# Pipelined transformer block with null-key self-attention, cross-attention and feed-forward

A Trainium2 kernel in raw Bass, and a series of changes to it. Each change is traced through the code, then its result is given.

The kernel runs 16 batches of 256 tokens through self-attention with null keys, cross-attention to a context and a merged feed-forward product. Each engine has its own queue, and iteration i mixes self-attention of batch i with cross-attention of batch i - 1, the feed-forward of batch i - 2 and projections for batch i + 2. The tensor engine writes eight PSUM banks: `psS`, `psT`, `psJ` and one bank `psY_bank` that holds the two `psY` slices and `psH`. Its helper `take` remembers, per bank name, which semaphore value says that the last product has been read, and waits for it before the next write. The vector and scalar engines copy products out, and counting semaphores that are raised once per step order all the queues.

## The inputs

The reference program's inputs, by name, type and shape:

~~~text
x: float32 [16, 256, 128]
ctx_1024: float32 [16, 64, 128]
L0_attn_gamma: float32 [128]
L0_attn_w_q: float32 [128, 1024]
L0_attn_w_kv: float32 [128, 2048]
L0_attn_null_kv: float32 [16, 4, 64]
L0_attn_q_scale: float32 [64]
L0_attn_k_scale: float32 [64]
L0_attn_w_out: float32 [1024, 128]
L0_xattn_wq: float32 [16, 8, 8]
L0_xattn_bq: float32 [16, 8]
L0_xattn_wk: float32 [16, 8, 8]
L0_xattn_bk: float32 [16, 8]
L0_xattn_wv: float32 [16, 8, 8]
L0_xattn_bv: float32 [16, 8]
L0_xattn_wo: float32 [128, 128]
L0_xattn_bo: float32 [128]
L0_ffn_W1: float32 [8, 512, 128]
L0_ffn_b1: float32 [8, 512]
L0_ffn_W2: float32 [8, 128, 512]
L0_ffn_b2: float32 [8, 128]
~~~

## The kernel

This version passes the check below. Parts that the changes do not touch are left out, as marked.

~~~python
import math
from contextlib import ExitStack
import numpy as np
import concourse.bass as bass
from concourse import mybir
F32 = mybir.dt.float32
F32R = mybir.dt.float32r
ALU = mybir.AluOpType
ACT = mybir.ActivationFunctionType
AX = mybir.AxisListType
P = 128
NB, SEQ = 16, 256
NT = SEQ // P
H, DH = 16, 64
HP = H // 2
HD = H * DH
NULLS = 2
NN = H * NULLS
CTX = 64
XH, XD = 16, 8
XHALF = 8
GROUPS = 8
INTER = 512
OC = INTER // P
EPS = 1e-5
ATTN_SCALE = 8.0
SEED_SCALE = 65536.0
MASKED = 1e30
QK_CHUNKS = 8
V_CHUNKS = 8
QK_DVE, QK_ACT = (), (0, 1, 2, 3, 4, 5, 6, 7)
V_DVE, V_ACT = (2,), (0, 1, 3, 4, 5, 6, 7)
PT_DVE, PT_ACT = (0, 2, 6, 8, 10), (1, 3, 4, 5, 7, 9, 11)
PC = 12
TILE_PC = (4, 8)
XC = 4
def slopes():
    start = 2.0 ** (-2.0 ** (-(math.log2(H) - 3.0)))
    return np.array([start * start ** i for i in range(H)], dtype=np.float32)
class Steps:
    def __init__(self, sem):
        self.sem, self.n = sem, 0
    def mark(self, ins):
        ins.then_inc(self.sem, 1)
        self.n += 1
    def value(self):
        return self.n
    def wait(self, eng):
        eng.wait_ge(self.sem, self.value())
def chunks_to(chunks, n, c):
    return len(chunks) * n + sum(k <= c for k in chunks)
def score_heads(t, c):
    n = 4 if t == 0 else 2
    return [2 * (n * (c // 2) + j) + c % 2 for j in range(n)]
def score_bank(t, c):
    return ((0 if t == 0 else TILE_PC[0]) + c) % 3
def need(eng, sem, value):
    if not (isinstance(value, int) and value <= 0):
        eng.wait_ge(sem, value)
def program(nc, x, ctxT, gamma, w_q, w_kv, wqT, wvT, wout, nk, nvT, q_scale, k_scale,
            xwq, xwk, xwv, xbq, xbk, xbv, xwoT, xbo, w1b, w2T, b2, ident_in, dist_in, nullbias_in,
            hmask_in, hmask2_in, out):
    with ExitStack() as ctx:
        def sb(name, shape, dt=F32):
            return ctx.enter_context(nc.sbuf_tensor(name, shape, dt))
        def sem(name):
            return ctx.enter_context(nc.semaphore(name))
        psS = [ctx.enter_context(nc.psum_tensor(f"psS{k}", [P, 512], F32)) for k in range(3)]
        psT = [ctx.enter_context(nc.psum_tensor(f"psT{k}", [P, 512], F32)) for k in range(2)]
        psJ = [ctx.enter_context(nc.psum_tensor(f"psJ{k}", [P, 512], F32)) for k in range(2)]
        psY_bank = ctx.enter_context(nc.psum_tensor("psY", [P, 512], F32))
        psY = [psY_bank[:, P * t:P * (t + 1)] for t in range(NT)]
        psH = psY_bank[:, SEQ:2 * SEQ]
        ident = sb("ident", [P, P])
        alibi = sb("alibi", [P, H, SEQ])
        nullbias = sb("nullbias", [P, NT, NN])
        xwide = sb("xwide", [P, XH // 4, 2, 32])
        hmask2 = sb("hmask2", [P, XHALF])
        gam = sb("gam", [P, 1])
        qks2 = sb("qks2", [P, 2])
        kscale = sb("kscale", [P, 1])
        wqk_hi = sb("wqk_hi", [P, 2 * HD], F32R)
        wqk_lo = sb("wqk_lo", [P, 2 * HD], F32R)
        wn_hi = sb("wn_hi", [P, NN], F32R)
        wn_lo = sb("wn_lo", [P, NN], F32R)
        m_hi = sb("m_hi", [P, H * P], F32R)
        m_lo = sb("m_lo", [P, H * P], F32R)
        null_v = sb("null_v", [NN, P])
        nkst = sb("nkst", [NN, 8])
        nkT = sb("nkT", [P, NN])
        xw = sb("xw", [P, 3, P])
# ... lines 92 to 99 left out
        w12raw = sb("w12raw", [P, 2, P])
        w12 = sb("w12", [P, 2, P])
        xin = sb("xin", [P, NT, P])
        xn = sb("xn", [P, NT, P])
        xnT_hi = [sb(f"xnT_hi{k}", [P, SEQ], F32R) for k in range(2)]
        xnT_lo = [sb(f"xnT_lo{k}", [P, SEQ], F32R) for k in range(2)]
        qk = [[sb(f"qk{k}_{t}", [P, 2 * HD]) for t in range(NT)] for k in range(2)]
        sq = sb("sq", [P, 2 * HD])
# ... lines 108 to 115 left out
        nullmin = sb("nullmin", [P, NT, H])
        qT = sb("qT", [P, HP, SEQ])
        kT = sb("kT", [P, HP, SEQ])
        val = sb("val", [P, NT, H * P])
        xres = sb("xres", [P, NT, P])
# ... lines 121 to 131 left out
        x1b = sb("x1b", [P, NT, P])
        x1T = sb("x1T", [P, SEQ])
        xqT = sb("xqT", [P, SEQ])
        kexp = sb("kexp", [P, XHALF, CTX])
        vexp = [sb(f"vexp{k}", [P, XH // 4, 2, 32]) for k in range(2)]
# ... lines 137 to 148 left out
        LN = ("ln1", "ln2", "ln3", "ln4")
# ... lines 150 to 268 left out
        def schedule(iteration):
            for i in range(NB):
                iteration(i, i % 2 == 1, (i - 1) // 2)
        def stages(i):
            return i + 3 < NB, i + 2 < NB, i + 1 < NB, i >= 1, i >= 2, 1 <= i < NB - 1
# ... lines 274 to 306 left out
            def ffn_load(g):
                sp.dma_start(w1s[:], w1_dram[:, g]).then_inc(ffn_loaded, 16)
                sp.dma_start(w2s[:], w2_dram[:, g]).then_inc(ffn_loaded, 16)
                sp.dma_start(b2s[:], b2[g]).then_inc(ffn_loaded, 16)
# ... lines 311 to 337 left out
        def _(pe):
            read = {}
            def take(bank, read_by, value):
                if bank in read:
                    need(pe, *read[bank])
                read[bank] = (read_by, value)
            def split_product(dst, hi, lo, whi, wlo):
                pe.matmul(dst, hi, whi, start=True, stop=False)
                pe.matmul(dst, hi, wlo, start=False, stop=False)
                return pe.matmul(dst, lo, whi, start=False, stop=True)
            def turn_null_keys():
                pe.wait_ge(nkrow_ready, 1)
                take('T0', nkT_copied, 1)
                pe.transpose(psT[0][:, 0:NN], nkrow, ident[0:NN, 0:NN]).then_inc(nkT_ready, 1)
            def merged_nulls():
                pe.wait_ge(h_loaded, 16 * 2)
# ... lines 354 to 389 left out
            def xn_turn(n):
# ... lines 391 to 394 left out
                mm.then_inc(xnT_ready, 1)
            def project_qk(n, c):
                if c == 0:
                    pe.wait_ge(xnT_split, n + 1)
                if isinstance(n, int) and n == 0 and c < 4:
                    pe.wait_ge(wsplit_ready, c + 1)
                t, j = c // 4, c % 4
                if c in QK_ACT:
                    take(f'J{c % 2}', qk_copied_act, chunks_to(QK_ACT, n, c))
                else:
                    take(f'J{c % 2}', qk_copied_dve, chunks_to(QK_DVE, n, c))
                tok, col = slice(P * t, P * (t + 1)), slice(512 * j, 512 * (j + 1))
                split_product(psJ[c % 2][:], xnT_hi[n % 2][:, tok], xnT_lo[n % 2][:, tok],
                              wqk_hi[:, col], wqk_lo[:, col]).then_inc(qk_ready, 1)
            def project_nulls(n):
                if isinstance(n, int) and n == 0:
                    pe.wait_ge(wn_split, 1)
                take('J0', nullraw_copied, n + 1)
                for t in range(NT):
                    tok = slice(P * t, P * (t + 1))
# ... lines 415 to 417 left out
            def project_v(n, c):
                t, j = c // 4, c % 4
                if isinstance(n, int) and n == 0 and c < 4:
                    pe.wait_ge(m_split, 2 * (c // 2) + 2)
                if c in V_ACT:
                    take(f'J{c % 2}', v_copied_act, chunks_to(V_ACT, n, c))
                else:
                    take(f'J{c % 2}', v_copied_dve, chunks_to(V_DVE, n, c))
                tok, col = slice(P * t, P * (t + 1)), slice(512 * j, 512 * (j + 1))
                split_product(psJ[c % 2][:], xnT_hi[n % 2][:, tok], xnT_lo[n % 2][:, tok],
                              m_hi[:, col], m_lo[:, col]).then_inc(v_ready, 1)
            def turn_qk(n, c):
                t, half, isk = c // 4, (c // 2) % 2, c % 2
                if half == 0:
                    pe.wait_ge(qk_normed, 2 * NT * n + 2 * t + isk + 1)
                take(f'S{isk}', kT_copied if isk else qT_copied, 2 * NT * n + c // 2 + 1)
                for j in range(4):
                    col = HD * isk + P * (4 * half + j)
                    mm = pe.transpose(psS[isk][:, P * j:P * (j + 1)], qk[n % 2][t][:, col:col + P], ident[:])
                mm.then_inc(qkT_ready, 1)
            def scores(b, t, pair):
                heads, keys = (4, P) if t == 0 else (2, SEQ)
                half = pair if t == 0 else pair // 2
                pe.wait_ge(qT_copied, 2 * NT * b + 2 * t + half + 1)
                pe.wait_ge(kT_copied, 2 * NT * b + 2 * t + half + 1)
                two = (2 * pair, 2 * pair + 1)
                for c in two:
                    before = 4 * c if t == 0 else H + 2 * c
                    take(f'S{score_bank(t, c)}', scores_masked, NT * H * b + before + heads)
                for j in range(heads):
                    for c in two:
                        h = score_heads(t, c)[j]
                        r = slice(DH * (h % 2), DH * (h % 2) + DH)
                        mm = pe.matmul(psS[score_bank(t, c)][:, keys * j:keys * (j + 1)],
                                       qT[r, h // 2, P * t:P * (t + 1)], kT[r, h // 2, 0:keys], start=True, stop=True)
                        if j == heads - 1:
                            mm.then_inc(scores_ready, 1)
            def evacuated(b, c):
                if c in PT_DVE:
                    pe.wait_ge(pT_copied_dve, chunks_to(PT_DVE, b, c))
                else:
                    pe.wait_ge(pT_copied_act, chunks_to(PT_ACT, b, c))
            def turn_probs(b, c):
                t, first = (0, 0) if c < TILE_PC[0] else (1, TILE_PC[0])
                pe.wait_ge(probs_normed, PC * b + c + 1)
                if c in PT_DVE:
                    take(f'T{c % 2}', pT_copied_dve, chunks_to(PT_DVE, b, c))
                else:
                    take(f'T{c % 2}', pT_copied_act, chunks_to(PT_ACT, b, c))
                for j in range(4):
                    blk = 4 * (c - first) + j
                    h, kt = blk // (t + 1), blk % (t + 1)
                    mm = pe.transpose(psT[c % 2][:, P * j:P * (j + 1)], pr[t][:, h, P * kt:P * (kt + 1)], ident[:])
                mm.then_inc(probsT_ready, 1)
            def weigh_values(b, c):
                t, first = (0, 0) if c < TILE_PC[0] else (1, TILE_PC[0])
                if c == 0:
                    need(pe, h2_added, b - 1)
                last = c if c < TILE_PC[0] else V_CHUNKS - 1
                pe.wait_ge(v_copied_dve, chunks_to(V_DVE, b, last))
                pe.wait_ge(v_copied_act, chunks_to(V_ACT, b, last))
                if c == TILE_PC[0]:
                    pe.wait_ge(y_added, NT * b + 1)
                evacuated(b, c)
                for j in range(4):
                    blk = 4 * (c - first) + j
                    h, kt = blk // (t + 1), blk % (t + 1)
                    mm = pe.matmul(psY[t], pT[c % 4][:, P * j:P * (j + 1)], val[:, kt, P * h:P * (h + 1)],
                                   start=(blk == 0), stop=False)
                mm.then_inc(pv_done, 1)
            def turn_nulls(b, t):
                pe.wait_ge(pnn_ready, NT * b + t + 1)
                take('J1', pnT_copied, NT * b + t + 1)
                pe.transpose(psJ[1][0:NN, 0:P], pnn[:, t, :], ident[:]).then_inc(nullT_ready, 1)
            def weigh_nulls(b, t):
                pe.wait_ge(pnT_copied, NT * b + t + 1)
                pe.matmul(psY[t], pnT[:, t, :], null_v[:], start=False, stop=True).then_inc(y_ready, 1)
            def x1_turn(b):
                pe.wait_ge(x1_ready, b + 1)
                take('T0', x1T_copied, b + 1)
                for t in range(NT):
                    mm = pe.transpose(psT[0][:, P * t:P * (t + 1)], x1[:, t, :], ident[:])
                mm.then_inc(x1T_ready, 1)
            def cross_q(b):
                pe.wait_ge(x1T_copied, b + 1)
                take('T1', xqT_copied, b + 1)
                pe.matmul(psT[1][:, 0:SEQ], xw[:, 0, :], x1T[:], start=True, stop=True).then_inc(xqT_ready, 1)
            def cross_scores(b, t):
                if t == 0:
                    pe.wait_ge(xqT_copied, b + 1)
                    pe.wait_ge(kexp_ready, b + 1)
                for half in range(2):
                    take(f'S{half}', xs_sub, XC * b + 2 * t + half + 1)
                tok = slice(P * t, P * (t + 1))
                for half in range(2):
                    r = slice(DH * half, DH * (half + 1))
                    pe.matmul(psS[half][:], xqT[r, tok], kexp[r, :, :].rearrange("p h k -> p (h k)"),
                              start=True, stop=True).then_inc(xscores_ready, 1)
            def merge_ffn(g):
                pe.wait_ge(ffn_loaded, 48 * (g + 1))
                take('J0', w12raw_copied, 2 * g + 2)
                for c in range(OC):
                    mm = pe.matmul(psJ[0][:, 0:P + 1], w2s[:, c, :], w1s[:, c, :], start=(c == 0), stop=(c == OC - 1))
                mm.then_inc(w12raw_ready, 1)
            def turn_ffn(g):
                pe.wait_ge(w12raw_copied, 2 * g + 2)
                take('J1', w12_copied, g + 1)
                for k in range(2):
                    mm = pe.transpose(psJ[1][:, P * k:P * (k + 1)], w12raw[:, k, :], ident[:])
                mm.then_inc(w12_ready, 1)
            def turn_cross_probs(b, k):
                t, half = k // 2, k % 2
                pe.wait_ge(xprobs_normed, NT * b + t + 1)
                take(f'T{half}', xpT_copied, XC * b + k + 1)
                for j in range(4):
                    p = 4 * half + j
                    mm = pe.transpose(psT[half][:, P * j:P * (j + 1)],
                                      xp[t][:, 2 * p:2 * p + 2, :].rearrange("p h k -> p (h k)"), ident[:])
                mm.then_inc(xprobsT_ready, 1)
            def weigh_cross_values(b, t):
                if t == 0:
                    pe.wait_ge(vexp_ready, b + 1)
                    take('S2', y2_added, b + 1)
                pe.wait_ge(xpT_copied, XC * b + 2 * t + 2)
                for r in range(2):
                    for j in range(XH // 4):
                        mm = pe.matmul(psS[2][32 * j:32 * (j + 1), SEQ + P * t:SEQ + P * (t + 1)], vexp[b % 2][:, j, r, :],
                                       xpT[j // 2][:, P * (2 * (j % 2) + r):P * (2 * (j % 2) + r + 1)],
                                       start=(r == 0), stop=(r == 1))
                mm.then_inc(xpv_done, 1)
            def merge_cross_heads(b):
                pe.wait_ge(xoT_copied, b + 1)
                for t in range(NT):
                    mm = pe.matmul(psS[2][:, P * t:P * (t + 1)], xoT[:, P * t:P * (t + 1)], xwo[:],
                                   start=True, stop=True)
                mm.then_inc(y2_ready, 1)
            def x2_turn(b):
                pe.wait_ge(x2_ready, b + 1)
                take('T0', x2T_copied, b + 1)
                for t in range(NT):
                    mm = pe.transpose(psT[0][:, P * t:P * (t + 1)], x2[:, t, :], ident[:])
                mm.then_inc(x2T_ready, 1)
            def feed_forward(b, g):
                pe.wait_ge(x2T_copied, b + 1)
                pe.wait_ge(w12_copied, g + 1)
                take('H', h2_added, b + 1)
                for t in range(NT):
                    mm = pe.matmul(psH[:, P * t:P * (t + 1)], x2T[:, P * t:P * (t + 1)], w12[:, 0, :],
                                   start=True, stop=True)
                mm.then_inc(h2_ready, 1)
            pe.wait_ge(c_loaded, 16 * 2)
            xn_turn(0)
            for c in range(4):
                project_qk(0, c)
            for c in range(4, QK_CHUNKS):
                project_qk(0, c)
            turn_null_keys()
            merged_values(0)
            merged_values(1)
            merged_nulls()
            merged_values(2)
            merged_values(3)
            null_values()
            project_nulls(0)
            for c in range(8):
                turn_qk(0, c)
            def iteration(i, w, g):
                d, f, a, c, e, p = stages(i)
                if i == 0:
                    xn_turn(1)
                scores(i, 0, 0)
                if c:
                    x1_turn(i - 1)
                project_v(i, 0)
                scores(i, 0, 1)
                if c:
                    cross_q(i - 1)
                if i == 0:
                    project_qk(1, 0)
                    project_qk(1, 1)
                project_v(i, 1)
                scores(i, 1, 0)
                if e:
                    x2_turn(i - 2)
                project_v(i, 2)
                scores(i, 1, 1)
                if e:
                    feed_forward(i - 2, (i - 2) // 2)
                project_v(i, 3)
                turn_probs(i, 0)
                turn_probs(i, 1)
                project_v(i, 4)
                scores(i, 1, 2)
                turn_nulls(i, 0)
                weigh_values(i, 0)
                turn_probs(i, 2)
                project_v(i, 5)
                weigh_values(i, 1)
                scores(i, 1, 3)
                turn_probs(i, 3)
                weigh_values(i, 2)
                weigh_values(i, 3)
                weigh_nulls(i, 0)
                if c:
                    cross_scores(i - 1, 0)
                project_v(i, 6)
                project_v(i, 7)
                if i == 0:
                    for k in range(2, QK_CHUNKS):
                        project_qk(1, k)
                    project_nulls(1)
                    context_kv()
                if f:
                    xn_turn(i + 2)
                if c:
                    cross_scores(i - 1, 1)
                turn_probs(i, 4)
                turn_probs(i, 5)
                turn_nulls(i, 1)
                if f:
                    project_qk(i + 2, 0)
                for k in range(4, PC):
                    weigh_values(i, k)
                    if k + 2 < PC:
                        turn_probs(i, k + 2)
                    if w and k == 5:
                        merge_ffn(g)
                    if a and k in (5, 7):
                        turn_qk(i + 1, k - 5)
                        turn_qk(i + 1, k - 4)
                    if f and k == 6:
                        project_qk(i + 2, 1)
                    if w and k == 7:
                        turn_ffn(g)
                    if f and k == 8:
                        project_qk(i + 2, 2)
                    if f and k == 9:
                        project_qk(i + 2, 3)
                    if f and k == 10:
                        project_qk(i + 2, 4)
                weigh_nulls(i, 1)
                if c:
                    turn_cross_probs(i - 1, 0)
                    turn_cross_probs(i - 1, 1)
                if f:
                    project_qk(i + 2, 5)
                if a:
                    turn_qk(i + 1, 4)
                    turn_qk(i + 1, 5)
                if c:
                    weigh_cross_values(i - 1, 0)
                    turn_cross_probs(i - 1, 2)
                    turn_cross_probs(i - 1, 3)
                if a:
                    turn_qk(i + 1, 6)
                    turn_qk(i + 1, 7)
                if f:
                    project_qk(i + 2, 6)
                if c:
                    weigh_cross_values(i - 1, 1)
                if f:
                    project_qk(i + 2, 7)
                if c:
                    merge_cross_heads(i - 1)
# ... lines 682 to 701 left out
        def _(dve):
# ... lines 703 to 708 left out
            def ln_begin(name, src, tiles, count):
                for t in tiles:
                    steps.mark(dve.bn_stats(st[name][:, t, :], src[:, t, :]))
                wait_apart(dve_step, steps.value())
                for t in tiles:
                    steps.mark(dve.bn_aggr(mv[name][:, t, :], st[name][:, t, :]))
                steps.wait(dve)
                a, z = tiles[0], tiles[-1] + 1
                dve.tensor_scalar(ve[name][:, a:z], mv[name][:, a:z, 1], EPS, None, ALU.add).then_inc(var_ready[name], 1)
# ... lines 718 to 734 left out
            def scale_rows():
                dve.wait_ge(s_loaded, 16 * 4)
                dve.scalar_tensor_tensor(out=kscale[:], in0=qks2[:, 0:1], scalar=-ATTN_SCALE * SEED_SCALE,
                                         in1=qks2[:, 1:2], op0=ALU.mult, op1=ALU.mult).then_inc(kscale_ready, 1)
# ... lines 739 to 783 left out
            def copy_null_v():
                dve.wait_ge(nullv_ready, 1)
                dve.tensor_copy(null_v[:], psT[0][0:NN, 0:P]).then_inc(nullv_copied, 1)
            def ln1_begin(n):
                dve.wait_ge(xin_loaded, 16 * (n + 1))
                ln_begin("ln1", xin, (0, 1), n + 1)
            def ln1_end(n):
                ln_end("ln1", xin, xn, (0, 1), n + 1).then_inc(xn_ready, 1)
# ... lines 792 to 803 left out
            def floor_squares(t):
                steps.wait(dve)
                dve.tensor_scalar(ssq[:, t, :], ssq[:, t, :], 1e-24, None, ALU.max).then_inc(ssq_ready, 1)
# ... lines 807 to 822 left out
            def copy_qk(n, c):
                t, j = c // 4, c % 4
                dve.wait_ge(qk_ready, QK_CHUNKS * n + c + 1)
                dve.tensor_copy(qk[n % 2][t][:, 512 * j:512 * (j + 1)], psJ[c % 2][:]).then_inc(qk_copied_dve, 1)
            def copy_v(n, c):
                dve.wait_ge(v_ready, V_CHUNKS * n + c + 1)
                dve.tensor_copy(val[:, c // 4, 512 * (c % 4):512 * (c % 4) + 512], psJ[c % 2][:]).then_inc(v_copied_dve, 1)
# ... lines 830 to 834 left out
            def mask_scores(b, t, chunks):
                keys = P if t == 0 else SEQ
                for c in chunks:
                    wait_apart(scores_ready, PC * b + (0 if t == 0 else TILE_PC[0]) + c + 1)
                    for j, h in enumerate(score_heads(t, c)):
                        dve.tensor_tensor_reduce(pr[t][:, h, :], psS[score_bank(t, c)][:, keys * j:keys * (j + 1)],
                                                 alibi[:, h, SEQ - keys:SEQ], 1.0, nullmin[:, t, h:h + 1],
                                                 ALU.add, ALU.min, nmin[:, t, h:h + 1]).then_inc(scores_masked, 1)
            def null_shift(b, t):
                dve.wait_ge(scores_masked, NT * H * b + H * (t + 1))
                dve.tensor_tensor(nulld[:, t, :].rearrange("p (h n) -> p h n", n=NULLS),
                                  nmin[:, t, :].unsqueeze(2).broadcast_to([P, H, NULLS]),
                                  nullneg[:, t, :].rearrange("p (h n) -> p h n", n=NULLS),
                                  ALU.subtract).then_inc(nulld_ready, 1)
            def denominators(b, t):
                dve.wait_ge(pn_ready, NT * b + t + 1)
                steps.mark(dve.tensor_reduce(den[:, t, :], dparts[:, t], AX.X, ALU.add))
                steps.wait(dve)
                dve.reciprocal(rden[:, t, :], den[:, t, :]).then_inc(rden_ready, 1)
                dve.wait_ge(rden_ready, NT * b + t + 1)
                dve.tensor_tensor(pnn[:, t, :].rearrange("p (h n) -> p h n", n=NULLS), dparts[:, t, :, 1:1 + NULLS],
                                  rden[:, t, :].unsqueeze(2).broadcast_to([P, H, NULLS]),
                                  ALU.mult).then_inc(pnn_ready, 1)
            def copy_pT(b, c):
                dve.wait_ge(probsT_ready, PC * b + c + 1)
                need(dve, pv_done, PC * b + c - 3)
                if c < 2:
                    need(dve, xpv_done, NT * (b - 1))
                dve.tensor_copy(pT[c % 4][:], psT[c % 2][:]).then_inc(pT_copied_dve, 1)
            def add_y(b, t):
                dve.wait_ge(y_ready, NT * b + t + 1)
# ... lines 866 to 868 left out
            def ln2_begin(b):
                dve.wait_ge(y_added, NT * (b + 1))
                ln_begin("ln2", r1, (0, 1), b + 1)
            def ln2_end(b):
                need(dve, x1b_ready, b)
                ln_end("ln2", r1, x1, (0, 1), b + 1).then_inc(x1_ready, 1)
            def shape_of_pairs():
# ... lines 876 to 881 left out
            def cross_shift(b, k):
                t, half = k // 2, k % 2
                hs = slice(8 * half, 8 * half + 8)
                dve.wait_ge(xscores_ready, XC * b + k + 1)
                s = psS[half][:].rearrange("p (h k) -> p h k", h=8)
                steps.mark(dve.tensor_reduce(xmax[:, t, hs], s, AX.X, ALU.max))
                steps.wait(dve)
                dve.tensor_tensor(xp[t][:, hs, :], s, xmax[:, t, hs].unsqueeze(2).broadcast_to([P, 8, CTX]),
                                  ALU.subtract).then_inc(xs_sub, 1)
            def cross_denominators(b, t):
                dve.wait_ge(xexp_done, NT * b + t + 1)
                steps.mark(dve.tensor_reduce(xden[:, t, :], xp[t][:], AX.X, ALU.add))
                steps.wait(dve)
                dve.reciprocal(xrden[:, t, :], xden[:, t, :]).then_inc(xrden_ready, 1)
            def add_y2(b):
                dve.wait_ge(y2_ready, b + 1)
                dve.wait_ge(x1b_ready, b + 1)
                dve.tensor_tensor(r2[:], psS[2][:, 0:SEQ].rearrange("p (t d) -> p t d", t=NT), x1b[:],
                                  ALU.add).then_inc(y2_added, 1)
            def ln3_begin(b):
                dve.wait_ge(y2_added, b + 1)
                ln_begin("ln3", r2, (0, 1), b + 1)
            def ln3_end(b):
                ln_end("ln3", r2, x2, (0, 1), b + 1).then_inc(x2_ready, 1)
            def add_h2(b):
                dve.wait_ge(h2_ready, b + 1)
                dve.wait_ge(x2b_ready, b + 1)
                dve.tensor_tensor(r3[:], psH.rearrange("p (t d) -> p t d", t=NT), x2b[:],
                                  ALU.add).then_inc(h2_added, 1)
                dve.wait_ge(h2_added, b + 1)
                ln_begin("ln4", r3, (0, 1), b + 1)
            def ln4_end(b):
                need(dve, stored, 16 * b)
                ln_end("ln4", r3, x3, (0, 1), b + 1).then_inc(x3_ready, 1)
            ln1_begin(0)
            ln1_end(0)
            split_wqk(0)
            split_xnT(0)
            split_wqk(1)
            split_wqk(2)
            split_wqk(3)
            null_squares()
            norm_null_keys()
            sum_squares(0, 0, 0)
            split_m(0)
            sum_squares(0, 0, 1)
# ... lines 928 to 949 left out
            def iteration(i, w, g):
# ... lines 951 to 955 left out
                if p:
                    sum_squares(i + 1, 1, 0)
                need(dve, probsT_ready, PC * (i - 1) + TILE_PC[0])
                mask_scores(i, 0, (0, 1))
                if p:
                    sum_squares(i + 1, 1, 1)
                    floor_squares(1)
                if e:
                    ln3_begin(i - 2)
                mask_scores(i, 0, (2, 3))
                null_shift(i, 0)
                if e:
                    ln3_end(i - 2)
                if p:
                    norms(i + 1, 1)
                if i == 0:
                    ln1_begin(2)
                    ln1_end(2)
                need(dve, probsT_ready, PC * i)
                for k in range(8):
                    mask_scores(i, 1, (k,))
                    if k == 1:
                        denominators(i, 0)
                    if k == 2:
                        copy_v(i, 2)
                    if k == 3:
                        if e:
                            add_h2(i - 2)
                        copy_pT(i, 0)
                    if k == 5:
                        copy_pT(i, 2)
                null_shift(i, 1)
                denominators(i, 1)
                if e:
                    ln4_end(i - 2)
                if c:
                    cross_shift(i - 1, 0)
                    cross_shift(i - 1, 1)
                if i == 0:
                    sum_squares(1, 0, 0)
                    sum_squares(1, 0, 1)
                    floor_squares(0)
                    sum_squares(1, 1, 0)
                    norms(1, 0)
                    sum_squares(1, 1, 1)
                    floor_squares(1)
                    norms(1, 1)
                if f:
                    split_xnT(i + 2)
                if c:
                    cross_shift(i - 1, 2)
                add_y(i, 0)
                if c:
# ... lines 1009 to 1049 left out
            cross_denominators(b, 1)
            add_h2(b - 1)
            ln4_end(b - 1)
            dve.wait_ge(x3_ready, b)
            add_y2(b)
            ln3_begin(b)
            ln3_end(b)
            add_h2(b)
            ln4_end(b)
        @block.scalar
        def _(act):
            steps = Steps(act_step)
            act.preload_act_table_set("natural_log_exp_and_others")
            def rsqrt_seed(v, tmp, res, scale):
                steps.mark(act.activation(tmp, v, ACT.Ln, scale=scale))
                steps.wait(act)
                return act.activation(res, tmp, ACT.Exp, scale=-0.5)
            def ln_seed(name, tiles, count):
                act.wait_ge(var_ready[name], count)
                a, z = tiles[0], tiles[-1] + 1
                rsqrt_seed(ve[name][:, a:z], lv[name][:, a:z], sd[name][:, a:z], 1.0).then_inc(seed_ready[name], 1)
            def null_keys_seed():
                act.wait_ge(nkssq_ready, 1)
                rsqrt_seed(nkst[:, 1:2], nkst[:, 2:3], nkst[:, 3:4], SEED_SCALE).then_inc(nkseed_ready, 1)
# ... lines 1074 to 1077 left out
            def copy_nkT():
                act.wait_ge(nkT_ready, 1)
                act.activation(nkT[:], psT[0][:, 0:NN], ACT.Copy).then_inc(nkT_copied, 1)
            def context_kv():
                act.wait_ge(g_loaded, 16 * 14)
# ... lines 1083 to 1090 left out
            def copy_qk(n, c):
                t, j = c // 4, c % 4
                act.wait_ge(qk_ready, QK_CHUNKS * n + c + 1)
                act.activation(qk[n % 2][t][:, 512 * j:512 * (j + 1)], psJ[c % 2][:], ACT.Copy).then_inc(qk_copied_act, 1)
            def square_qk(n, t, half):
                act.wait_ge(qk_copied_act, chunks_to(QK_ACT, n, 4 * t + 2 * half + 1))
                act.wait_ge(qk_copied_dve, chunks_to(QK_DVE, n, 4 * t + 2 * half + 1))
                if half == 0:
                    need(act, ssq_ready, NT * n + t)
                col = slice(HD * half, HD * (half + 1))
                act.activation(sq[:, col], qk[n % 2][t][:, col], ACT.Square).then_inc(qk_squared, 1)
            def qk_seed(n, t):
                act.wait_ge(ssq_ready, NT * n + t + 1)
                rsqrt_seed(ssq[:, t, :], lnq[:, t, :], seedq[:, t, :], SEED_SCALE).then_inc(qkseed_ready, 1)
# ... lines 1105 to 1109 left out
            def copy_v(n, c):
                act.wait_ge(v_ready, V_CHUNKS * n + c + 1)
                act.activation(val[:, c // 4, 512 * (c % 4):512 * (c % 4) + 512], psJ[c % 2][:],
                               ACT.Copy).then_inc(v_copied_act, 1)
# ... lines 1114 to 1119 left out
            def exponentials(b, t, chunks):
                for c in chunks:
                    for j, h in enumerate(score_heads(t, c)):
                        act.wait_ge(scores_masked, NT * H * b + H * t + len(score_heads(t, c)) * c + j + 1)
                        act.activation(pr[t][:, h, :], pr[t][:, h, :], ACT.Exp, bias=nmin[:, t, h:h + 1], scale=-1.0,
                                       accum_out=dparts[:, t, h, 0:1]).then_inc(exp_done, 1)
            def null_exponentials(b, t):
                act.wait_ge(nulld_ready, NT * b + t + 1)
                act.activation(dparts[:, t, :, 1:1 + NULLS], nulld[:, t, :].rearrange("p (h n) -> p h n", n=NULLS),
                               ACT.Exp).then_inc(pn_ready, 1)
            def copy_pnT(b, t):
                act.wait_ge(nullT_ready, NT * b + t + 1)
                act.activation(pnT[:, t, :], psJ[1][0:NN, 0:P], ACT.Copy).then_inc(pnT_copied, 1)
            def copy_pT(b, c):
                act.wait_ge(probsT_ready, PC * b + c + 1)
                need(act, pv_done, PC * b + c - 3)
                if c < 2:
                    need(act, xpv_done, NT * (b - 1))
                act.activation(pT[c % 4][:], psT[c % 2][:], ACT.Copy).then_inc(pT_copied_act, 1)
            def copy_x1T(b):
                act.wait_ge(x1T_ready, b + 1)
                act.activation(x1T[:], psT[0][:, 0:SEQ], ACT.Copy).then_inc(x1T_copied, 1)
            def copy_xqT(b):
                act.wait_ge(xqT_ready, b + 1)
                act.activation(xqT[:], psT[1][:, 0:SEQ], ACT.Identity, bias=xb[:, 0:1]).then_inc(xqT_copied, 1)
            def cross_exponentials(b, t):
                act.wait_ge(xs_sub, XC * b + 2 * (t + 1))
                act.activation(xp[t][:], xp[t][:], ACT.Exp, scale=float(XD) ** -0.5).then_inc(xexp_done, 1)
            def copy_xoT(b):
                act.wait_ge(xpv_done, NT * (b + 1))
                act.activation(xoT[:], psS[2][:, SEQ:2 * SEQ], ACT.Identity, bias=xb[:, 2:3]).then_inc(xoT_copied, 1)
            def copy_w12raw(g):
                act.wait_ge(w12raw_ready, g + 1)
# ... lines 1153 to 1155 left out
            def copy_w12(g):
                act.wait_ge(w12_ready, g + 1)
                act.activation(w12[:].rearrange("p a d -> p (a d)"), psJ[1][:, 0:2 * P], ACT.Copy).then_inc(w12_copied, 1)
            def copy_xpT(b, k):
                act.wait_ge(xprobsT_ready, XC * b + k + 1)
                need(act, xpv_done, NT * b + k // 2)
                act.wait_ge(pv_done, min(PC * (b + 2), PC * NB))
                act.activation(xpT[k % 2][:], psT[k % 2][:], ACT.Copy).then_inc(xpT_copied, 1)
            def copy_x2T(b):
                act.wait_ge(x2T_ready, b + 1)
                act.activation(x2T[:], psT[0][:, 0:SEQ], ACT.Copy).then_inc(x2T_copied, 1)
            ln_seed("ln1", (0, 1), 1)
            make_alibi(range(8))
            copy_qk(0, 0)
# ... lines 1170 to 1187 left out
            for k in range(2 * NT):
                copy_kT(0, k)
            ln_seed("ln1", (0, 1), 2)
            def iteration(i, w, g):
                d, f, a, c, e, p = stages(i)
# ... lines 1193 to 1197 left out
                if i == 0:
                    copy_qk(1, 0)
                    copy_qk(1, 1)
                copy_v(i, 1)
                if p:
                    qk_seed(i + 1, 1)
                if e:
                    ln_seed("ln3", (0, 1), i - 1)
                if c:
                    copy_xqT(i - 1)
                exponentials(i, 0, (2, 3))
                null_exponentials(i, 0)
                if i == 0:
                    ln_seed("ln1", (0, 1), 3)
                exponentials(i, 1, (0,))
                if e:
                    copy_x2T(i - 2)
                exponentials(i, 1, (1, 2))
                copy_v(i, 3)
                exponentials(i, 1, (3,))
                copy_v(i, 4)
                copy_pnT(i, 0)
                copy_pT(i, 1)
                exponentials(i, 1, (4, 5))
                copy_v(i, 5)
                if e:
                    ln_seed("ln4", (0, 1), i - 1)
                copy_pT(i, 3)
                exponentials(i, 1, (6, 7))
                null_exponentials(i, 1)
                copy_v(i, 6)
                copy_v(i, 7)
                if i == 0:
                    copy_qk(1, 2)
                    copy_qk(1, 3)
                    square_qk(1, 0, 0)
                    square_qk(1, 0, 1)
                    for k in range(4, QK_CHUNKS):
                        copy_qk(1, k)
                    copy_nullraw(1)
                    qk_seed(1, 0)
                    square_qk(1, 1, 0)
                    square_qk(1, 1, 1)
                    qk_seed(1, 1)
                    context_kv()
                if c:
                    cross_exponentials(i - 1, 0)
                copy_pT(i, 4)
                copy_pT(i, 5)
                copy_pnT(i, 1)
                if c:
                    cross_exponentials(i - 1, 1)
                if f:
                    copy_qk(i + 2, 0)
                if d:
                    ln_seed("ln1", (0, 1), i + 4)
                copy_pT(i, 7)
                if w:
                    copy_w12raw(g)
                if a:
                    copy_kT(i + 1, 0)
                if f:
                    copy_qk(i + 2, 1)
                if a:
                    copy_kT(i + 1, 1)
                copy_pT(i, 9)
                if w:
                    copy_w12(g)
                if f:
                    copy_qk(i + 2, 2)
                copy_pT(i, 11)
                if f:
                    square_qk(i + 2, 0, 0)
                    copy_qk(i + 2, 3)
                    copy_qk(i + 2, 4)
                    square_qk(i + 2, 0, 1)
                if c:
                    copy_xpT(i - 1, 0)
                    copy_xpT(i - 1, 1)
                ln_seed("ln2", (0, 1), i + 1)
                if f:
                    copy_qk(i + 2, 5)
                if a:
                    copy_kT(i + 1, 2)
                if f:
                    qk_seed(i + 2, 0)
                if c:
                    copy_xpT(i - 1, 2)
                    copy_xpT(i - 1, 3)
                if a:
# ... lines 1288 to 1298 left out
            b = NB - 1
            ln_seed("ln3", (0, 1), b)
            copy_x1T(b)
            copy_xqT(b)
            cross_exponentials(b, 0)
            copy_x2T(b - 1)
            cross_exponentials(b, 1)
            ln_seed("ln4", (0, 1), b)
            for k in range(XC):
                copy_xpT(b, k)
            copy_xoT(b)
            ln_seed("ln3", (0, 1), NB)
            copy_x2T(b)
            ln_seed("ln4", (0, 1), NB)
        @block.gpsimd
        def _(pool):
# ... lines 1315 to 1390 left out
def kernel(x, ctx_1024, L0_attn_gamma, L0_attn_w_q, L0_attn_w_kv, L0_attn_null_kv, L0_attn_q_scale,
# ... lines 1392 to 1395 left out
    def pairs(w):
        return w.reshape(HP, P, w.shape[1]).transpose(1, 0, 2)
# ... lines 1398 to 1403 left out
    def halves_twice(m):
        m = m.reshape(m.shape[0], 2, DH)
        return np.concatenate([m, m], axis=2)
# ... lines 1407 to 1449 left out
    args = {n: nc.dram_tensor(n, a.shape, mybir.dt.from_np(a.dtype), kind="ExternalInput").ap()
            for n, a in arrays.items()}
    out = nc.dram_tensor("out", (NB, SEQ, P), F32, kind="ExternalOutput").ap()
# ... lines 1453 to 1456 left out
~~~

## The check

Each version is built for the chip and then run in the instruction-level simulator with its race detector on. The run must end, and the outputs must be finite and agree with the reference within bounds. A version can fail by a data race (a PSUM bank conflict among them), a semaphore race, a deadlock, NaN or inf, wrong values, a read of memory that it has not written, or a refusal by the build. The simulator fills memory that was never written with NaN and refuses most reads of bytes that still belong to an earlier tile.

## Change 1, to the kernel above

~~~diff
--- before.py
+++ after.py
@@ -979,9 +979,9 @@
                     if k == 2:
                         copy_v(i, 2)
                     if k == 3:
-                        if e:
-                            add_h2(i - 2)
                         copy_pT(i, 0)
+                    if k == 4 and e:
+                        add_h2(i - 2)
                     if k == 5:
                         copy_pT(i, 2)
                 null_shift(i, 1)
~~~

On the vector queue, `add_h2(i - 2)` moves from ahead of `copy_pT(i, 0)` to just after `mask_scores(i, 1, (4,))`. Two things are to be checked: whether the scores that `mask_scores(i, 1, (4,))` waits for are issued on the tensor queue ahead of the `h2_added` wait in `weigh_values(i, 0)`, and whether `add_h2` finishes reading `psH` before `weigh_values(i, 0)` writes `psY_bank`.

`scores(b, t, pair)` issues chunks `2 * pair` and `2 * pair + 1`, so chunk 4 of tile 1 comes from `scores(i, 1, 2)`. `mask_scores(i, 1, (4,))` waits for `scores_ready` at 12i + 9, which that call raises. On the tensor queue it stands ahead of `turn_nulls(i, 0)` and `weigh_values(i, 0)`. Its banks, `S2` and `S0`, were last held by chunks 1 and 2, which the vector queue masks at k = 1 and 2. `project_v(i, 4)` before it needs `copy_v(i, 2)`, also at k = 2, and `turn_nulls(i, 0)` needs `denominators(i, 0)` at k = 1. These steps all precede the new place of `add_h2`, so the queues do not wait in a circle.

The read of `psH` carries `.then_inc(h2_added, 1)`, once per batch, so `add_h2(i - 2)` brings the count to i - 1. `weigh_values(i, 0)` opens with `need(pe, h2_added, b - 1)`, the same i - 1, before its first matmul into `psY_bank`. The read is complete by then. For i = 0 and 1 there is no `add_h2`, and `need` emits no wait.

Verdict: it passes the check.

Result: the version passed the check.

## Change 2, to the kernel above

~~~diff
--- before.py
+++ after.py
@@ -70,7 +70,6 @@
         psJ = [ctx.enter_context(nc.psum_tensor(f"psJ{k}", [P, 512], F32)) for k in range(2)]
         psY_bank = ctx.enter_context(nc.psum_tensor("psY", [P, 512], F32))
         psY = [psY_bank[:, P * t:P * (t + 1)] for t in range(NT)]
-        psH = psY_bank[:, SEQ:2 * SEQ]
         ident = sb("ident", [P, P])
         alibi = sb("alibi", [P, H, SEQ])
         nullbias = sb("nullbias", [P, NT, NN])
@@ -471,8 +470,6 @@
                 mm.then_inc(probsT_ready, 1)
             def weigh_values(b, c):
                 t, first = (0, 0) if c < TILE_PC[0] else (1, TILE_PC[0])
-                if c == 0:
-                    need(pe, h2_added, b - 1)
                 last = c if c < TILE_PC[0] else V_CHUNKS - 1
                 pe.wait_ge(v_copied_dve, chunks_to(V_DVE, b, last))
                 pe.wait_ge(v_copied_act, chunks_to(V_ACT, b, last))
@@ -560,9 +557,9 @@
             def feed_forward(b, g):
                 pe.wait_ge(x2T_copied, b + 1)
                 pe.wait_ge(w12_copied, g + 1)
-                take('H', h2_added, b + 1)
+                take('T1', h2_added, b + 1)
                 for t in range(NT):
-                    mm = pe.matmul(psH[:, P * t:P * (t + 1)], x2T[:, P * t:P * (t + 1)], w12[:, 0, :],
+                    mm = pe.matmul(psT[1][:, P * t:P * (t + 1)], x2T[:, P * t:P * (t + 1)], w12[:, 0, :],
                                    start=True, stop=True)
                 mm.then_inc(h2_ready, 1)
             pe.wait_ge(c_loaded, 16 * 2)
@@ -600,9 +597,9 @@
                 if e:
                     x2_turn(i - 2)
                 project_v(i, 2)
-                scores(i, 1, 1)
                 if e:
                     feed_forward(i - 2, (i - 2) // 2)
+                scores(i, 1, 1)
                 project_v(i, 3)
                 turn_probs(i, 0)
                 turn_probs(i, 1)
@@ -633,7 +630,6 @@
                     cross_scores(i - 1, 1)
                 turn_probs(i, 4)
                 turn_probs(i, 5)
-                turn_nulls(i, 1)
                 if f:
                     project_qk(i + 2, 0)
                 for k in range(4, PC):
@@ -651,8 +647,10 @@
                         turn_ffn(g)
                     if f and k == 8:
                         project_qk(i + 2, 2)
-                    if f and k == 9:
-                        project_qk(i + 2, 3)
+                    if k == 9:
+                        turn_nulls(i, 1)
+                        if f:
+                            project_qk(i + 2, 3)
                     if f and k == 10:
                         project_qk(i + 2, 4)
                 weigh_nulls(i, 1)
@@ -906,7 +904,7 @@
             def add_h2(b):
                 dve.wait_ge(h2_ready, b + 1)
                 dve.wait_ge(x2b_ready, b + 1)
-                dve.tensor_tensor(r3[:], psH.rearrange("p (t d) -> p t d", t=NT), x2b[:],
+                dve.tensor_tensor(r3[:], psT[1][:, 0:SEQ].rearrange("p (t d) -> p t d", t=NT), x2b[:],
                                   ALU.add).then_inc(h2_added, 1)
                 dve.wait_ge(h2_added, b + 1)
                 ln_begin("ln4", r3, (0, 1), b + 1)
@@ -978,16 +976,16 @@
                         denominators(i, 0)
                     if k == 2:
                         copy_v(i, 2)
-                    if k == 3:
                         if e:
                             add_h2(i - 2)
+                    if k == 3:
                         copy_pT(i, 0)
+                    if k == 4 and e:
+                        ln4_end(i - 2)
                     if k == 5:
                         copy_pT(i, 2)
                 null_shift(i, 1)
                 denominators(i, 1)
-                if e:
-                    ln4_end(i - 2)
                 if c:
                     cross_shift(i - 1, 0)
                     cross_shift(i - 1, 1)
@@ -1213,6 +1211,8 @@
                 if e:
                     copy_x2T(i - 2)
                 exponentials(i, 1, (1, 2))
+                if e:
+                    ln_seed("ln4", (0, 1), i - 1)
                 copy_v(i, 3)
                 exponentials(i, 1, (3,))
                 copy_v(i, 4)
@@ -1244,7 +1244,6 @@
                     cross_exponentials(i - 1, 0)
                 copy_pT(i, 4)
                 copy_pT(i, 5)
-                copy_pnT(i, 1)
                 if c:
                     cross_exponentials(i - 1, 1)
                 if f:
@@ -1266,6 +1265,7 @@
                 if f:
                     copy_qk(i + 2, 2)
                 copy_pT(i, 11)
+                copy_pnT(i, 1)
                 if f:
                     square_qk(i + 2, 0, 0)
                     copy_qk(i + 2, 3)
~~~

The feed-forward product moves from `psH` to `psT[1]`, the `h2_added` wait leaves `weigh_values`, the ln4 and `turn_nulls(i, 1)` steps get new places, and an `ln_seed("ln4", ...)` call is added. Two things are to be checked: whether every later writer of `psT[1]` waits for `h2_added`, and whether the `seed_ready["ln4"]` increments per batch match the counts that `ln4_end` expects.

`feed_forward(i - 2)` calls `take('T1', h2_added, b + 1)`, which records `h2_added` at i - 1 for that bank. The next call on `'T1'` in the tensor queue is the one in `turn_probs(i, 1)`, and it waits for that value. `add_h2(i - 2)` follows `mask_scores(i, 1, (2,))`, whose scores come from `scores(i, 1, 1)`, ahead of `turn_probs(i, 1)`. The bank is held until it is read, and the wait can be met.

Each `ln_seed` call raises `seed_ready[name]` by 1, and `ln4_end(b)` passes the count b + 1. The scalar queue's iteration now calls `ln_seed("ln4", (0, 1), i - 1)` twice: after `exponentials(i, 1, (1, 2))`, and still after `copy_v(i, 5)`. The second call's wait on `var_ready` is already met, so iteration 2 leaves the count at 2.

In iteration 3 `ln4_end(1)` needs a count of 2, which batch 0 alone has supplied. The vector engine can read the ln4 seed `sd[name]` before or while the scalar engine writes batch 1's seed there. Nothing orders that write and that read, which is a data race.

Verdict: it fails with a data race.

Result: the version failed with a data race.

~~~text
RaceCondition: Single-core race (core 0)
READ(ln_small) without proper synchronization with prior op WRITE(ln_small) which is Activation instruction #354, but this READ is only synchronized with Activation instructions through #348.
Prior Instruction I-11826 : ACT Activation wait:S[act_step]>=25 out=[dt.float32@ln_small_set+22:[[40, 128], [1, 2]]] in=[dt.float32@ln_small_set+14:[[40, 128], [1, 2]], 0, -0.5, 0] func=ActivationFunctionType.Exp  update:S[ln4_seed_ready]++1
Current Instruction I-7965 : DVE TensorTensor wait:S[ln4_seed_ready]>=2 out=[dt.float32@ln_small_set+30:[[40, 128], [1, 2]]] in=[dt.float32@ln_small_set+22:[[40, 128], [1, 2]], dt.float32@ln_small_set+22:[[40, 128], [1, 2]]] op=AluOpType.mult  update:S[dve_step]++1
~~~

## Change 3, to the kernel above

~~~diff
--- before.py
+++ after.py
@@ -471,8 +471,6 @@
                 mm.then_inc(probsT_ready, 1)
             def weigh_values(b, c):
                 t, first = (0, 0) if c < TILE_PC[0] else (1, TILE_PC[0])
-                if c == 0:
-                    need(pe, h2_added, b - 1)
                 last = c if c < TILE_PC[0] else V_CHUNKS - 1
                 pe.wait_ge(v_copied_dve, chunks_to(V_DVE, b, last))
                 pe.wait_ge(v_copied_act, chunks_to(V_ACT, b, last))
~~~

The tensor engine's wait on `h2_added` at the start of `weigh_values(b, 0)` is removed, while `psH` stays in `psY_bank`. Two things are to be checked: whether another wait of `weigh_values(b, 0)` implies that `add_h2(b - 2)` has read `psH`, and whether `feed_forward` and `weigh_values` accumulation groups never overlap in time within `psY_bank`.

At k = 3 the vector queue runs `add_h2(i - 2)` and then `copy_pT(i, 0)`. Directly after its read of `psH`, `add_h2` has `dve.wait_ge(h2_added, b + 1)`, so the queue goes on only when the read has completed. On the tensor queue `weigh_values(i, 0)` still calls `evacuated(b, c)`. Chunk 0 is in `PT_DVE`, so it waits for `pT_copied_dve` at 5i + 1, the increment of `copy_pT(i, 0)`. That value cannot appear before `psH` has been read, so the kept wait implies the removed one.

`feed_forward` uses `start=True`, and the Trainium skill page "PSUM — Partial Sum Buffer" states that such a matmul clears the written bits of its whole bank. It stands after `weigh_nulls(i - 1, 1)`, whose `stop=True` closes the last group of the previous batch, and before `weigh_values(i, 0)`, whose `start=(blk == 0)` opens the next. The `psY[0]` group then ends with `weigh_nulls(i, 0)` before `weigh_values(i, 4)` opens `psY[1]`. Matmuls complete in program order, so no group is open when `feed_forward` writes.

Verdict: it passes the check.

Result: the version passed the check.

## Change 4, to the kernel above

~~~diff
--- before.py
+++ after.py
@@ -70,7 +70,6 @@
         psJ = [ctx.enter_context(nc.psum_tensor(f"psJ{k}", [P, 512], F32)) for k in range(2)]
         psY_bank = ctx.enter_context(nc.psum_tensor("psY", [P, 512], F32))
         psY = [psY_bank[:, P * t:P * (t + 1)] for t in range(NT)]
-        psH = psY_bank[:, SEQ:2 * SEQ]
         ident = sb("ident", [P, P])
         alibi = sb("alibi", [P, H, SEQ])
         nullbias = sb("nullbias", [P, NT, NN])
@@ -560,9 +559,9 @@
             def feed_forward(b, g):
                 pe.wait_ge(x2T_copied, b + 1)
                 pe.wait_ge(w12_copied, g + 1)
-                take('H', h2_added, b + 1)
+                take('T1', h2_added, b + 1)
                 for t in range(NT):
-                    mm = pe.matmul(psH[:, P * t:P * (t + 1)], x2T[:, P * t:P * (t + 1)], w12[:, 0, :],
+                    mm = pe.matmul(psT[1][:, P * t:P * (t + 1)], x2T[:, P * t:P * (t + 1)], w12[:, 0, :],
                                    start=True, stop=True)
                 mm.then_inc(h2_ready, 1)
             pe.wait_ge(c_loaded, 16 * 2)
@@ -600,9 +599,9 @@
                 if e:
                     x2_turn(i - 2)
                 project_v(i, 2)
-                scores(i, 1, 1)
                 if e:
                     feed_forward(i - 2, (i - 2) // 2)
+                scores(i, 1, 1)
                 project_v(i, 3)
                 turn_probs(i, 0)
                 turn_probs(i, 1)
@@ -633,7 +632,6 @@
                     cross_scores(i - 1, 1)
                 turn_probs(i, 4)
                 turn_probs(i, 5)
-                turn_nulls(i, 1)
                 if f:
                     project_qk(i + 2, 0)
                 for k in range(4, PC):
@@ -651,8 +649,10 @@
                         turn_ffn(g)
                     if f and k == 8:
                         project_qk(i + 2, 2)
-                    if f and k == 9:
-                        project_qk(i + 2, 3)
+                    if k == 9:
+                        turn_nulls(i, 1)
+                        if f:
+                            project_qk(i + 2, 3)
                     if f and k == 10:
                         project_qk(i + 2, 4)
                 weigh_nulls(i, 1)
@@ -906,7 +906,7 @@
             def add_h2(b):
                 dve.wait_ge(h2_ready, b + 1)
                 dve.wait_ge(x2b_ready, b + 1)
-                dve.tensor_tensor(r3[:], psH.rearrange("p (t d) -> p t d", t=NT), x2b[:],
+                dve.tensor_tensor(r3[:], psT[1][:, 0:SEQ].rearrange("p (t d) -> p t d", t=NT), x2b[:],
                                   ALU.add).then_inc(h2_added, 1)
                 dve.wait_ge(h2_added, b + 1)
                 ln_begin("ln4", r3, (0, 1), b + 1)
@@ -978,16 +978,16 @@
                         denominators(i, 0)
                     if k == 2:
                         copy_v(i, 2)
-                    if k == 3:
                         if e:
                             add_h2(i - 2)
+                    if k == 3:
                         copy_pT(i, 0)
+                    if k == 4 and e:
+                        ln4_end(i - 2)
                     if k == 5:
                         copy_pT(i, 2)
                 null_shift(i, 1)
                 denominators(i, 1)
-                if e:
-                    ln4_end(i - 2)
                 if c:
                     cross_shift(i - 1, 0)
                     cross_shift(i - 1, 1)
@@ -1213,6 +1213,8 @@
                 if e:
                     copy_x2T(i - 2)
                 exponentials(i, 1, (1, 2))
+                if e:
+                    ln_seed("ln4", (0, 1), i - 1)
                 copy_v(i, 3)
                 exponentials(i, 1, (3,))
                 copy_v(i, 4)
@@ -1220,8 +1222,6 @@
                 copy_pT(i, 1)
                 exponentials(i, 1, (4, 5))
                 copy_v(i, 5)
-                if e:
-                    ln_seed("ln4", (0, 1), i - 1)
                 copy_pT(i, 3)
                 exponentials(i, 1, (6, 7))
                 null_exponentials(i, 1)
@@ -1244,7 +1244,6 @@
                     cross_exponentials(i - 1, 0)
                 copy_pT(i, 4)
                 copy_pT(i, 5)
-                copy_pnT(i, 1)
                 if c:
                     cross_exponentials(i - 1, 1)
                 if f:
@@ -1266,6 +1265,7 @@
                 if f:
                     copy_qk(i + 2, 2)
                 copy_pT(i, 11)
+                copy_pnT(i, 1)
                 if f:
                     square_qk(i + 2, 0, 0)
                     copy_qk(i + 2, 3)
~~~

The feed-forward product moves from `psH` to `psT[1]`, and `feed_forward`, `add_h2`, `ln4_end`, the ln4 seed, `turn_nulls(i, 1)` and `copy_pnT(i, 1)` are moved to match. Two things are to be checked: whether `turn_probs(i, 1)` overwrites `psT[1]` only after `add_h2` has read it, and whether `turn_nulls(i, 1)` and `copy_pnT(i, 1)` hand over `psJ[1]` in an order both queues can complete.

`feed_forward(i - 2)` takes `'T1'` after `cross_q(i - 1)`, so it waits for `xqT_copied`, and it leaves `h2_added` at i - 1 as the bank's condition. The next taker is `turn_probs(i, 1)`, which waits for exactly that. `add_h2(i - 2)` runs on the vector queue at k = 2, after `mask_scores(i, 1, (2,))` and `copy_v(i, 2)`. Their producers, `scores(i, 1, 1)` and `project_v(i, 2)`, stand ahead of `turn_probs(i, 1)`. The overwrite comes after the read, and the wait is reachable.

The tensor queue uses `J1` in the order `project_qk(i + 2, 1)` at k = 6, `turn_ffn(g)` at k = 7 in odd iterations, then `turn_nulls(i, 1)` and `project_qk(i + 2, 3)` at k = 9. The scalar queue reads in the same order: `copy_qk(i + 2, 1)`, `copy_w12(g)`, `copy_pnT(i, 1)`, `copy_qk(i + 2, 3)`. In front of `copy_pnT(i, 1)` stands `copy_pT(i, 11)`, and `turn_probs(i, 11)` is issued just before `turn_nulls(i, 1)`. Each take finds its reader ahead on the other queue, so both queues advance.

Verdict: it passes the check.

Result: the version passed the check.

## Change 5, on top of change 4

~~~diff
--- before.py
+++ after.py
@@ -470,8 +470,6 @@
                 mm.then_inc(probsT_ready, 1)
             def weigh_values(b, c):
                 t, first = (0, 0) if c < TILE_PC[0] else (1, TILE_PC[0])
-                if c == 0:
-                    need(pe, h2_added, b - 1)
                 last = c if c < TILE_PC[0] else V_CHUNKS - 1
                 pe.wait_ge(v_copied_dve, chunks_to(V_DVE, b, last))
                 pe.wait_ge(v_copied_act, chunks_to(V_ACT, b, last))
~~~

The tensor engine's wait on `h2_added` at the start of `weigh_values(b, 0)` is removed, with the feed-forward product already in `psT[1]`. Two things are to be checked: whether `add_h2` reads nothing in the `psY_bank` that `weigh_values` writes, and whether the `take('T1', ...)` calls alone keep `psT[1]` intact until `h2_added` is raised.

In the version it starts from, `add_h2` reads `psT[1][:, 0:SEQ]`, and the name `psH` is gone. `weigh_values` writes `psY[t]`, a slice of `psY_bank`, which is another 2 KiB bank than `psT[1]`. The readers of `psY` keep their own order: `x1_turn(i - 1)`, earlier on the tensor queue, waits for `x1_ready`, and `ln2_begin(i - 1)` waited for `y_added` at 2i before that. The removed line guarded a read that no longer touches this bank.

`feed_forward(i - 2)` leaves `h2_added` at i - 1 under `'T1'`. The next taker, `turn_probs(i, 1)`, waits for it, and it stands ahead of `weigh_values(i, 0)`, so the tensor queue has already passed that count when it gets there. `h2_added` rises with the completion of the read itself. `add_h2(i - 2)` at k = 2 depends on `scores(i, 1, 1)` and `project_v(i, 2)`, both issued ahead of `turn_probs(i, 1)`, so the wait is met. The product stays whole until it is read, without the removed line.

Verdict: it passes the check.

Result: the version passed the check.

## Change 6, to the kernel above

~~~diff
--- before.py
+++ after.py
@@ -651,8 +651,10 @@
                         turn_ffn(g)
                     if f and k == 8:
                         project_qk(i + 2, 2)
-                    if f and k == 9:
-                        project_qk(i + 2, 3)
+                    if k == 9:
+                        turn_nulls(i, 1)
+                        if f:
+                            project_qk(i + 2, 3)
                     if f and k == 10:
                         project_qk(i + 2, 4)
                 weigh_nulls(i, 1)
@@ -906,7 +908,7 @@
             def add_h2(b):
                 dve.wait_ge(h2_ready, b + 1)
                 dve.wait_ge(x2b_ready, b + 1)
-                dve.tensor_tensor(r3[:], psH.rearrange("p (t d) -> p t d", t=NT), x2b[:],
+                dve.tensor_tensor(r3[:], psT[1][:, 0:SEQ].rearrange("p (t d) -> p t d", t=NT), x2b[:],
                                   ALU.add).then_inc(h2_added, 1)
                 dve.wait_ge(h2_added, b + 1)
                 ln_begin("ln4", r3, (0, 1), b + 1)
~~~

A `turn_nulls(i, 1)` call is inserted at `k == 9` of the tensor queue's loop, and `add_h2` reads its product from `psT[1]` in place of `psH`. Two things are to be checked: whether `add_h2` reads the bank that `feed_forward` writes, and whether the `nullT_ready` increments per batch match the counts that `copy_pnT` waits for.

`feed_forward` still writes `psH` and raises `h2_ready`, while `add_h2` now reads `psT[1][:, 0:SEQ]`, a bank used by `cross_q` and `turn_probs`. The read takes the wrong data, and no take on `'T1'` waits for `h2_added`. This is a fault, but `e` is `i >= 2`, so the first `add_h2` runs in iteration 2.

`turn_nulls(i, 1)` is still called after `turn_probs(i, 5)` and now again at k = 9. Each call raises `nullT_ready` by 1, so a batch gives 3, while `copy_pnT(b, t)` counts 2 per batch with `NT * b + t + 1`. After iteration 0 the semaphore stands at 3.

In iteration 1 `copy_pnT(1, 0)` waits for 3, which is already there. Just before it, `copy_v(1, 4)` has waited only for `project_v(1, 4)`. On the tensor queue `scores(1, 1, 2)` and then `turn_nulls(1, 0)` still follow. The scalar engine can therefore read `psJ[1]` before or while that transpose writes it. Nothing orders the two, and this race comes one iteration before the other fault.

Verdict: it fails with a data race.

Result: the version failed with a data race.

~~~text
PsumBankConflict: PSUM bank conflict (core 0): Activation READ(psJ1) and the earlier PE WRITE(psJ1) both use PSUM bank 6, partitions 0-31, and nothing orders them: the earlier instruction is PE instruction #447 and engine Activation is only synchronized with PE instructions through #442. Two engines may not access one 2048-byte PSUM bank within the same 32-partition quadrant at the same time, reads included and whether or not their bytes overlap (here partitions 0-31 on PE and 0-31 on Activation): the bank is one single-ported RAM per partition and the hardware does not arbitrate. On trn2 the NEFF runs to completion and NRT reports TRAINIUM_NC_ERROR_TYPE_PSUM_COLLISION (NRT_EXEC_COMPLETED_WITH_ERR, code 1004), a colliding read can return corrupted data and a colliding Activation or DVE write is mostly dropped; measured for every pairing of a PE write, an Activation read or write and a DVE read or write in one block, clean across quadrants and across banks. Order the two with a semaphore wait, or put them on different banks. (neuron-cc's scheduler fences such pairs, in a pass concourse does not run; Tile serializes the accesses to each PSUM bank.)
[cut]
~~~
